# Four-bank transpose ring, with the MLP's PSUM banks folded into the Gram banks and extraction split 1:3 between vector and scalar engines

A Trainium2 kernel in raw Bass, reviewed for correctness before it was run.

## The reference

~~~python
import numpy as np
import jax
import jax.numpy as jnp
def _softmax(x, axis=-1):
    return jax.nn.softmax(x, axis=axis)
def _gelu(x):
    return jax.nn.gelu(x, approximate=True)
def _silu(x):
    return jax.nn.silu(x)
def _sigmoid(x):
    return jax.nn.sigmoid(x)
def _layernorm(x, axis=-1, eps=1e-05):
    m = jnp.mean(x, axis=axis, keepdims=True)
    v = jnp.var(x, axis=axis, keepdims=True)
    return (x - m) / jnp.sqrt(v + eps)
def _scatter_add(tgt, idx, src, axis=0):
    return tgt.at[idx].add(src)
def _segment_sum(src, seg, n):
    return jax.ops.segment_sum(src, seg, n)
kernel_name = 'mk_dlrm_tower_d1_rec_r8_13f8ab'
def setup_inputs(seed: int=0):
    np.random.seed(seed)
    _w = jnp.asarray
    def _rec_inputs():
        import jax
        import jax.numpy as jnp
        _tk = jax.random.key(seed)
        dense_ctx = jax.random.normal(jax.random.fold_in(_tk, 190), (2048, 16), jnp.float32)
        ids = jnp.stack([jax.random.randint(jax.random.fold_in(_tk, 200 + f), (2048,), 0, v, jnp.int32) for f, v in enumerate([125000, 1000, 1250, 1250, 12500, 1000, 12500, 1000, 1000, 1250, 1250, 12500, 12500, 1000, 12500, 12500, 1000, 1250, 1000, 1000, 1000, 1250, 1000, 12500, 1250, 1000, 12500])], axis=1)
        tbl_0 = 0.05 * jax.random.normal(jax.random.fold_in(_tk, 500 + 0), (125000, 128), jnp.float32)
        tbl_1 = 0.05 * jax.random.normal(jax.random.fold_in(_tk, 500 + 1), (1000, 128), jnp.float32)
        tbl_2 = 0.05 * jax.random.normal(jax.random.fold_in(_tk, 500 + 2), (1250, 128), jnp.float32)
        tbl_3 = 0.05 * jax.random.normal(jax.random.fold_in(_tk, 500 + 3), (1250, 128), jnp.float32)
        tbl_4 = 0.05 * jax.random.normal(jax.random.fold_in(_tk, 500 + 4), (12500, 128), jnp.float32)
        tbl_5 = 0.05 * jax.random.normal(jax.random.fold_in(_tk, 500 + 5), (1000, 128), jnp.float32)
        tbl_6 = 0.05 * jax.random.normal(jax.random.fold_in(_tk, 500 + 6), (12500, 128), jnp.float32)
        tbl_7 = 0.05 * jax.random.normal(jax.random.fold_in(_tk, 500 + 7), (1000, 128), jnp.float32)
        tbl_8 = 0.05 * jax.random.normal(jax.random.fold_in(_tk, 500 + 8), (1000, 128), jnp.float32)
        tbl_9 = 0.05 * jax.random.normal(jax.random.fold_in(_tk, 500 + 9), (1250, 128), jnp.float32)
        tbl_10 = 0.05 * jax.random.normal(jax.random.fold_in(_tk, 500 + 10), (1250, 128), jnp.float32)
        tbl_11 = 0.05 * jax.random.normal(jax.random.fold_in(_tk, 500 + 11), (12500, 128), jnp.float32)
        tbl_12 = 0.05 * jax.random.normal(jax.random.fold_in(_tk, 500 + 12), (12500, 128), jnp.float32)
        tbl_13 = 0.05 * jax.random.normal(jax.random.fold_in(_tk, 500 + 13), (1000, 128), jnp.float32)
        tbl_14 = 0.05 * jax.random.normal(jax.random.fold_in(_tk, 500 + 14), (12500, 128), jnp.float32)
        tbl_15 = 0.05 * jax.random.normal(jax.random.fold_in(_tk, 500 + 15), (12500, 128), jnp.float32)
        tbl_16 = 0.05 * jax.random.normal(jax.random.fold_in(_tk, 500 + 16), (1000, 128), jnp.float32)
        tbl_17 = 0.05 * jax.random.normal(jax.random.fold_in(_tk, 500 + 17), (1250, 128), jnp.float32)
        tbl_18 = 0.05 * jax.random.normal(jax.random.fold_in(_tk, 500 + 18), (1000, 128), jnp.float32)
        tbl_19 = 0.05 * jax.random.normal(jax.random.fold_in(_tk, 500 + 19), (1000, 128), jnp.float32)
        tbl_20 = 0.05 * jax.random.normal(jax.random.fold_in(_tk, 500 + 20), (1000, 128), jnp.float32)
        tbl_21 = 0.05 * jax.random.normal(jax.random.fold_in(_tk, 500 + 21), (1250, 128), jnp.float32)
        tbl_22 = 0.05 * jax.random.normal(jax.random.fold_in(_tk, 500 + 22), (1000, 128), jnp.float32)
        tbl_23 = 0.05 * jax.random.normal(jax.random.fold_in(_tk, 500 + 23), (12500, 128), jnp.float32)
        tbl_24 = 0.05 * jax.random.normal(jax.random.fold_in(_tk, 500 + 24), (1250, 128), jnp.float32)
        tbl_25 = 0.05 * jax.random.normal(jax.random.fold_in(_tk, 500 + 25), (1000, 128), jnp.float32)
        tbl_26 = 0.05 * jax.random.normal(jax.random.fold_in(_tk, 500 + 26), (12500, 128), jnp.float32)
        _rk = jax.random.fold_in(_tk, 7)
        W_top1 = 0.0521996 * jax.random.normal(jax.random.fold_in(_tk, 801), (367, 512), jnp.float32)
        W_top2 = 0.0441942 * jax.random.normal(jax.random.fold_in(_tk, 802), (512, 256), jnp.float32)
        W_top3 = 0.0625 * jax.random.normal(jax.random.fold_in(_tk, 803), (256, 1), jnp.float32)
        b_top1 = jnp.zeros((512,), jnp.float32)
        b_top2 = jnp.zeros((256,), jnp.float32)
        return (dense_ctx, ids, tbl_0, tbl_1, tbl_2, tbl_3, tbl_4, tbl_5, tbl_6, tbl_7, tbl_8, tbl_9, tbl_10, tbl_11, tbl_12, tbl_13, tbl_14, tbl_15, tbl_16, tbl_17, tbl_18, tbl_19, tbl_20, tbl_21, tbl_22, tbl_23, tbl_24, tbl_25, tbl_26, W_top1, b_top1, W_top2, b_top2, W_top3)
    dense_ctx, ids, tbl_0, tbl_1, tbl_2, tbl_3, tbl_4, tbl_5, tbl_6, tbl_7, tbl_8, tbl_9, tbl_10, tbl_11, tbl_12, tbl_13, tbl_14, tbl_15, tbl_16, tbl_17, tbl_18, tbl_19, tbl_20, tbl_21, tbl_22, tbl_23, tbl_24, tbl_25, tbl_26, W_top1, b_top1, W_top2, b_top2, W_top3 = _rec_inputs()
    def _L0_rec_setup():
        import jax, jax.numpy as jnp
        import numpy as np
        def _tri_indices(num_feas):
            return np.array([i * num_feas + j for j in range(1, num_feas) for i in range(j)], dtype=np.int32)
        key = jax.random.key(seed)
        batch, num_feas, embed_dim = (2048, 27, 128)
        inputs = jax.random.normal(key, (batch, num_feas, embed_dim), dtype=jnp.float32)
        return {'inputs': inputs, 'num_feas': num_feas}
    _L0_rec_all = _L0_rec_setup()
    _L0_rec_in = {k: v for k, v in _L0_rec_all.items() if k in ()}
    del _L0_rec_all
    return {'dense_ctx': dense_ctx, 'ids': ids, 'tbl_0': tbl_0, 'tbl_1': tbl_1, 'tbl_2': tbl_2, 'tbl_3': tbl_3, 'tbl_4': tbl_4, 'tbl_5': tbl_5, 'tbl_6': tbl_6, 'tbl_7': tbl_7, 'tbl_8': tbl_8, 'tbl_9': tbl_9, 'tbl_10': tbl_10, 'tbl_11': tbl_11, 'tbl_12': tbl_12, 'tbl_13': tbl_13, 'tbl_14': tbl_14, 'tbl_15': tbl_15, 'tbl_16': tbl_16, 'tbl_17': tbl_17, 'tbl_18': tbl_18, 'tbl_19': tbl_19, 'tbl_20': tbl_20, 'tbl_21': tbl_21, 'tbl_22': tbl_22, 'tbl_23': tbl_23, 'tbl_24': tbl_24, 'tbl_25': tbl_25, 'tbl_26': tbl_26, 'W_top1': W_top1, 'b_top1': b_top1, 'W_top2': W_top2, 'b_top2': b_top2, 'W_top3': W_top3}
def reference(dense_ctx, ids, tbl_0, tbl_1, tbl_2, tbl_3, tbl_4, tbl_5, tbl_6, tbl_7, tbl_8, tbl_9, tbl_10, tbl_11, tbl_12, tbl_13, tbl_14, tbl_15, tbl_16, tbl_17, tbl_18, tbl_19, tbl_20, tbl_21, tbl_22, tbl_23, tbl_24, tbl_25, tbl_26, W_top1, b_top1, W_top2, b_top2, W_top3):
    import jax
    import jax.numpy as jnp
    def _L0_rec_ref(inputs, num_feas):
        import jax, jax.numpy as jnp
        import numpy as np
        def _tri_indices(num_feas):
            return np.array([i * num_feas + j for j in range(1, num_feas) for i in range(j)], dtype=np.int32)
        dot = jnp.einsum('bnd,bmd->bnm', inputs, inputs)
        idx = jnp.asarray(_tri_indices(num_feas))
        flat = dot.reshape(inputs.shape[0], num_feas * num_feas)
        return flat[:, idx]
    e = jnp.stack([tbl_0[ids[:, 0]], tbl_1[ids[:, 1]], tbl_2[ids[:, 2]], tbl_3[ids[:, 3]], tbl_4[ids[:, 4]], tbl_5[ids[:, 5]], tbl_6[ids[:, 6]], tbl_7[ids[:, 7]], tbl_8[ids[:, 8]], tbl_9[ids[:, 9]], tbl_10[ids[:, 10]], tbl_11[ids[:, 11]], tbl_12[ids[:, 12]], tbl_13[ids[:, 13]], tbl_14[ids[:, 14]], tbl_15[ids[:, 15]], tbl_16[ids[:, 16]], tbl_17[ids[:, 17]], tbl_18[ids[:, 18]], tbl_19[ids[:, 19]], tbl_20[ids[:, 20]], tbl_21[ids[:, 21]], tbl_22[ids[:, 22]], tbl_23[ids[:, 23]], tbl_24[ids[:, 24]], tbl_25[ids[:, 25]], tbl_26[ids[:, 26]]], axis=1)
    z = _L0_rec_ref(e, 27)
    z = z.reshape(z.shape[0], -1)
    h = jnp.concatenate([z, dense_ctx], axis=1)
    h = jnp.maximum(h @ W_top1 + b_top1, 0.0)
    h = jnp.maximum(h @ W_top2 + b_top2, 0.0)
    y = h @ W_top3
    return y
_drawn_inputs = setup_inputs
def setup_inputs(seed=0):
    import zlib
    import numpy as np
    out = dict(_drawn_inputs(seed))
    spreads = {'b_top1': (0.0, 0.1), 'b_top2': (0.0, 0.1)}
    factors = {}
    for name, (base, spread) in spreads.items():
        noise = np.random.default_rng([zlib.crc32(name.encode()), seed]).standard_normal(out[name].shape)
        drawn = base * np.exp(spread * noise) if base else spread * noise
        out[name] = jnp.asarray(drawn.astype(out[name].dtype))
    for name, factor in factors.items():
        out[name] = (out[name] * factor).astype(out[name].dtype)
    return out
~~~

## The kernel before

This version passed the check below.

~~~python
from contextlib import ExitStack
import concourse.bass as bass
from concourse import mybir
F32 = mybir.dt.float32
F32R = mybir.dt.float32r
I32 = mybir.dt.int32
ALU = mybir.AluOpType
ACT = mybir.ActivationFunctionType
P = 128
BATCH, NF, D = 2048, 27, 128
DENSE = 16
H1, H2 = 512, 256
ROWS = 1000
ONEHOT = [1, 5, 7, 8, 13, 16]
GATHERED = [f for f in range(NF) if f not in ONEHOT]
FEATURE = GATHERED + ONEHOT
TILES = BATCH // P
PAIRS = TILES // 2
PB = 2 * P
SLOTS = 32
Q = P // SLOTS
GW = (Q - 1) * SLOTS + NF
HALF = NF // 2
NB = HALF + 1
KT = -(-NB // Q)
BANK = 512
GPB = BANK // P
CB = 2
CHUNKS = P // (Q * GPB * CB)
O1, O2 = H1 // P, H2 // P
LAST_R, LAST_T = HALF // KT, HALF % KT
DENSE_P = SLOTS * LAST_R + HALF
NX, NGATH = len(ONEHOT), len(GATHERED)
RT = -(-ROWS // P)
GROUP = 3
NG = NGATH // GROUP
GROUPS = [list(range(GROUP * g, GROUP * (g + 1) if g < NG - 1 else NGATH)) for g in range(NG)]
OHB = 3 if NX % 3 == 0 else 4
def ring_order():
    order = []
    for g in range(max(NG, NX)):
        order += [("A", g)] * (g < NG) + [("X", g)] * (g < NX)
    return order + [("B", g) for g in range(NG)]
def k_rows(t):
    return P if t <= LAST_T else SLOTS * LAST_R
RING = ring_order()
SELECTS = 4
EARLY = 3
NR = len(RING)
A_END = NR - NG
assert NR % 2 == 0 and NX % OHB == 0
def build(nc, dense_t, ids, ids_t, low_half, tables, w1, b1, w2, b2, w3, out):
    with ExitStack() as ctx:
        def sb(name, shape, dt=F32):
            return ctx.enter_context(nc.sbuf_tensor(name, shape, dt))
        def psum(name, shape):
            return ctx.enter_context(nc.psum_tensor(name, shape, F32))
        def sem(name):
            return ctx.enter_context(nc.semaphore(name))
        ident = sb("ident", [P, P])
        idx = [sb(f"idx{h}", [P, NF], I32) for h in range(2)]
        e = [sb(f"e{h}", [P, NGATH, D]) for h in range(2)]
        eT = sb("eT", [P, 2, P, SLOTS])
        row_i = sb("row_i", [P, RT], I32)
        row_f = sb("row_f", [P, RT])
        ids_x = sb("ids_x", [P, NX, PB], I32)
        raw = [sb(f"raw{n}", [P, RT, D]) for n in range(2)]
        hi = sb("hi", [P, NX, RT, D], F32R)
        lo = sb("lo", [P, NX, RT, D], F32R)
        oh = [sb(f"oh{n}", [P, RT, PB], F32R) for n in range(OHB)]
        z = sb("z", [P, 2, KT, PB])
        from_low = sb("from_low", [P, KT], I32)
        w1_sb = sb("w1_sb", [P, KT, H1])
        w2_sb = sb("w2_sb", [P, O1, H2])
        w3_sb = sb("w3_sb", [P, O2])
        b1_sb = sb("b1_sb", [P, O1])
        b2_sb = sb("b2_sb", [P, O2])
        h1 = sb("h1", [P, O1, PB])
        h2 = sb("h2", [P, O2, PB])
        y = sb("y", [1, P + BATCH])
        ring_ps = [psum(f"ring_ps{n}", [P, BANK // P, P]) for n in range(2)]
        gram_ps = [psum(f"gram_ps{n}", [P, CB, BANK]) for n in range(2)]
        mlp_ps = [psum(f"mlp_ps{n}", [P, 2, PB]) for n in range(2)]
        s_w = sem("weights_loaded")
        s_b = sem("biases_loaded")
        s_raw = [sem(f"raw{n}_loaded") for n in range(2)]
        s_split = sem("table_split")
        s_hi = sem("table_high_part")
        s_dense = sem("dense_loaded")
        s_ids = [sem(f"ids{h}_loaded") for h in range(2)]
        s_idx = sem("ids_x_loaded")
        s_gath = [[sem(f"gathered{h}_{g}") for g in range(NG)] for h in range(2)]
        s_sgo = sem("ids_load_begun")
        s_go = sem("gather_begun")
        s_zero = sem("pads_zeroed")
        s_id0 = sem("ident_zeroed")
        s_ident = sem("ident_ready")
        s_row = sem("row_numbers")
        s_rowf = sem("row_numbers_float")
        s_oh = sem("onehot_ready")
        s_ring = sem("ring_bank_filled")
        s_ev = sem("ring_bank_evacuated")
        s_gram = sem("gram_chunk_ready")
        s_extv = sem("gram_chunk_extracted_by_vector")
        s_exta = sem("gram_chunk_extracted_by_scalar")
        s_vgo = sem("selection_begun")
        s_mask = sem("mask_loaded")
        s_sel = sem("z_part_selected")
        s_l1 = sem("layer1_bank_ready")
        s_h1 = sem("h1_bank_ready")
        s_l2 = sem("layer2_ready")
        s_h2 = sem("h2_ready")
        s_l3 = sem("layer3_ready")
        s_y = sem("y_ready")
        s_out = sem("out_stored")
        zin = z[:, 1]
        dense_rows = zin[DENSE_P:DENSE_P + DENSE, LAST_T, :]
        def rows_of(k):
            return min(P, ROWS - k * P)
        def place(h):
            return P * (1 - h)
        def extract(copy, quads, c, h):
            n = CHUNKS * h + c
            b0 = place(h) + c * CB * GPB * Q
            samples = z[:, :, :, b0:b0 + CB * GPB * Q].rearrange("p v t (g q) -> p q g v t", q=Q)
            products = gram_ps[n % 2][:, :, :].rearrange("p a (g c) -> p (a g) c", c=P)
            for q in quads:
                own = products[SLOTS * q:SLOTS * q + NF, :, q * NF:(q + 1) * NF]
                for r in range(LAST_R + 1):
                    nt = min(KT, HALF - KT * r)
                    pairs = bass.AP(own.tensor, own.offset + KT * r,
                                    [list(own.ap[0]), list(own.ap[1]), [HALF + 1, 2], [1, nt]])
                    copy(samples[SLOTS * r:SLOTS * r + NF, q, :, :, 0:nt], pairs)
                last = copy(samples[SLOTS * LAST_R:SLOTS * LAST_R + HALF, q, :, 1, LAST_T],
                            products[SLOTS * q:SLOTS * q + HALF, :, q * NF + HALF])
            return last
        print("SBUF left", nc.sbuf_bytes_remaining)
        block = ctx.enter_context(nc.Block())
        @block.sync
        def _(sp):
            def load_ids(h, tile):
                sp.dma_start(idx[h][:, :], ids[bass.ds(tile * P, P), :]).then_inc(s_ids[h], 16)
            def gathers_done(h, i):
                for g in reversed(range(NG)):
                    sp.wait_ge(s_gath[h][g], 16 * len(GROUPS[g]) * (i + 1))
                    if g == NG - 1:
                        nc.sync.sem_inc(s_sgo, 1)
            def load_ids_x(i):
                sp.dma_start(ids_x[:, :, :], ids_t[:, bass.ds(i * PB, PB)].partition_broadcast(P)).then_inc(s_idx, 16)
            load_ids(0, 0)
            load_ids(1, 1)
            load_ids_x(0)
            sp.dma_start(from_low[:, :], low_half).then_inc(s_mask, 16)
            for u, f in enumerate(ONEHOT):
                if u >= 2:
                    sp.wait_ge(s_split, u - 1)
                full = ROWS // P
                sp.dma_start(raw[u % 2][:, 0:full, :],
                             tables[f][0:full * P, :].rearrange("(k p) d -> p k d", p=P)).then_inc(s_raw[u % 2], 16)
                sp.dma_start(raw[u % 2][0:ROWS - full * P, full, :],
                             tables[f][full * P:ROWS, :]).then_inc(s_raw[u % 2], 16)
            sp.wait_ge(s_zero, 2)
            sp.dma_start(dense_rows[:, P:PB], dense_t[:, 0:P]).then_inc(s_dense, 16)
            with sp.Fori(1, PAIRS) as i:
                gathers_done(0, i - 1)
                load_ids(0, 2 * i)
                sp.wait_ge(s_oh, NX * i)
                load_ids_x(i)
                gathers_done(1, i - 1)
                load_ids(1, 2 * i + 1)
                sp.wait_ge(s_l1, 2 * i)
                sp.dma_start(dense_rows, dense_t[:, bass.ds(i * PB - P, PB)]).then_inc(s_dense, 16)
            sp.wait_ge(s_l1, 2 * PAIRS)
            sp.dma_start(dense_rows[:, 0:P], dense_t[:, BATCH - P:BATCH]).then_inc(s_dense, 16)
            sp.wait_ge(s_y, PAIRS + 1)
            sp.dma_start(out.rearrange("b o -> o b"), y[:, P:P + BATCH]).then_inc(s_out, 16)
            sp.wait_ge(s_out, 16)
        @block.gpsimd
        def _(pool):
            def gather_tile(h, i, first=False):
                pool.wait_ge(s_ids[h], 16 * (i + 1))
                nc.gpsimd.sem_inc(s_go, 1)
                for g, group in enumerate(GROUPS):
                    if not first:
                        pool.wait_ge(s_ring, NR * (i - 1) + RING.index(("AB"[h], g)) + 1)
                        nc.gpsimd.sem_inc(s_go, 1)
                    for s in group:
                        f = FEATURE[s]
                        pool.indirect_dma_start(
                            out=e[h][:, s, :], out_offset=None, in_=tables[f],
                            in_offset=bass.IndirectOffsetOnAxis(ap=idx[h][:, f:f + 1], axis=0),
                        ).then_inc(s_gath[h][g], 16)
            nc.gpsimd.memset(ident[:, :], 0.0).then_inc(s_id0, 1)
            nc.gpsimd.iota(row_i[:, :], pattern=[[P, RT]], base=0, channel_multiplier=1).then_inc(s_row, 1)
            pool.wait_ge(s_id0, 1)
            nc.gpsimd.affine_select(out=ident[:, :], in_=ident[:, :], compare_op=ALU.not_equal, fill=1.0,
                                    base=0, pattern=[[-1, P]], channel_multiplier=1).then_inc(s_ident, 1)
            gather_tile(0, 0, True)
            gather_tile(1, 0, True)
            with pool.Fori(1, PAIRS) as i:
                gather_tile(0, i)
                gather_tile(1, i)
        @block.tensor
        def _(pe):
            def fill(n, i, first):
                kind, g = RING[n]
                if not (first and n < 2):
                    pe.wait_ge(s_ev, NR * i + n - 1)
                if kind == "X":
                    pe.wait_ge(s_oh, NX * i + g + 1)
                    for k in range(RT):
                        rows = rows_of(k)
                        for part in (hi, lo):
                            last = nc.tensor.matmul(
                                ring_ps[n % 2][:, 0:2, :].rearrange("d a b -> d (a b)"),
                                part[0:rows, g, k, :], oh[g % OHB][0:rows, k, :],
                                start=(k == 0 and part is hi), stop=(k == RT - 1 and part is lo))
                else:
                    h = "AB".index(kind)
                    pe.wait_ge(s_gath[h][g], 16 * len(GROUPS[g]) * (i + 1))
                    for k, s in enumerate(GROUPS[g]):
                        last = nc.tensor.transpose(ring_ps[n % 2][:, k, :], e[h][:, s, :], ident[:, :])
                last.then_inc(s_ring, 1)
            def gram_tile(h, i, first=False):
                pe.wait_ge(s_ev, NR * i + (A_END if h == 0 else NR))
                for c in range(CHUNKS):
                    n = CHUNKS * h + c
                    if not (first and n < 2):
                        pe.wait_ge(s_extv, 2 * CHUNKS * i + n - 1)
                        pe.wait_ge(s_exta, 2 * CHUNKS * i + n - 1)
                    for k in range(CB * GPB):
                        b = (c * CB * GPB + k) * Q
                        col = (k % GPB) * P
                        slots = eT[:, h, b:b + Q, :].rearrange("d q s -> d (q s)")[:, 0:GW]
                        last = nc.tensor.matmul(gram_ps[n % 2][0:GW, k // GPB, col:col + Q * NF], slots,
                                                eT[:, h, b:b + Q, 0:NF], start=True, stop=True)
                    last.then_inc(s_gram, 1)
            def layer1(m, half, cols):
                for o in range(2 * half, 2 * half + 2):
                    for t in range(KT):
                        last = nc.tensor.matmul(mlp_ps[half][:, o % 2, cols],
                                                w1_sb[0:k_rows(t), t, o * P:(o + 1) * P],
                                                zin[0:k_rows(t), t, cols],
                                                start=(t == 0), stop=(t == KT - 1))
                last.then_inc(s_l1, 1)
            def layer2(m, cols):
                pe.wait_ge(s_h1, 2 * (m + 1))
                for o in range(O2):
                    for k in range(O1):
                        last = nc.tensor.matmul(mlp_ps[0][:, o, cols], w2_sb[:, k, o * P:(o + 1) * P],
                                                h1[:, k, cols], start=(k == 0), stop=(k == O1 - 1))
                last.then_inc(s_l2, 1)
            def layer3(m, cols):
                pe.wait_ge(s_h2, m + 1)
                for k in range(O2):
                    last = nc.tensor.matmul(mlp_ps[1][0:1, 0, cols], w3_sb[:, k:k + 1], h2[:, k, cols],
                                            start=(k == 0), stop=(k == O2 - 1))
                last.then_inc(s_l3, 1)
            def step_b(i, first=False):
                cols = slice(0, PB)
                for g in range(EARLY):
                    fill(A_END + g, i, False)
                pe.wait_ge(s_sel, SELECTS * (2 * i + 1))
                pe.wait_ge(s_dense, 16 * (i + 1))
                if not first:
                    pe.wait_ge(s_h2, i)
                layer1(i, 0, cols)
                if not first:
                    pe.wait_ge(s_y, i)
                layer1(i, 1, cols)
                for g in range(EARLY, NG):
                    fill(A_END + g, i, False)
                layer2(i, cols)
            pe.wait_ge(s_ident, 1)
            for n in range(A_END):
                fill(n, 0, True)
            pe.wait_ge(s_zero, 2)
            gram_tile(0, 0, True)
            pe.wait_ge(s_w, 2 * 16)
            pe.wait_ge(s_b, 3 * 16)
            step_b(0, True)
            with pe.Fori(1, PAIRS) as i:
                gram_tile(1, i - 1)
                for n in range(A_END):
                    fill(n, i, False)
                layer3(i - 1, slice(0, PB))
                gram_tile(0, i)
                step_b(i)
            gram_tile(1, PAIRS - 1)
            layer3(PAIRS - 1, slice(0, PB))
            tail = slice(0, P)
            pe.wait_ge(s_sel, SELECTS * TILES)
            pe.wait_ge(s_dense, 16 * (PAIRS + 1))
            layer1(PAIRS, 0, tail)
            pe.wait_ge(s_y, PAIRS)
            layer1(PAIRS, 1, tail)
            layer2(PAIRS, tail)
            layer3(PAIRS, tail)
        @block.scalar
        def _(act):
            def evacuate(n, i):
                kind, g = RING[n]
                act.wait_ge(s_ring, NR * i + n + 1)
                if kind == "X":
                    nc.scalar.copy(eT[:, :, :, NGATH + g], ring_ps[n % 2][:, 0:2, :]).then_inc(s_ev, 1)
                else:
                    h, s, ns = "AB".index(kind), GROUPS[g][0], len(GROUPS[g])
                    nc.scalar.copy(eT[:, h, :, s:s + ns].rearrange("d b s -> d s b"),
                                   ring_ps[n % 2][:, 0:ns, :]).then_inc(s_ev, 1)
            def extract_tile(h, i):
                for c in range(CHUNKS):
                    act.wait_ge(s_gram, CHUNKS * (2 * i + h) + c + 1)
                    extract(nc.scalar.copy, (2, 3), c, h).then_inc(s_exta, 1)
            def output(m, samples, cols):
                act.wait_ge(s_l3, m + 1)
                nc.scalar.copy(y[:, samples], mlp_ps[1][0:1, 0, cols]).then_inc(s_y, 1)
            def evacuate_b(i):
                for n in range(A_END, NR):
                    evacuate(n, i)
            act.dma_start(b1_sb[:, :], b1).then_inc(s_b, 16)
            act.dma_start(b2_sb[:, :], b2).then_inc(s_b, 16)
            act.dma_start(w3_sb[:, :], w3).then_inc(s_b, 16)
            act.dma_start(w1_sb[:, :, :], w1).then_inc(s_w, 16)
            act.dma_start(w2_sb[:, :, :], w2.rearrange("(k p) o -> p k o", p=P)).then_inc(s_w, 16)
            for n in range(A_END):
                evacuate(n, 0)
            act.wait_ge(s_zero, 2)
            extract_tile(0, 0)
            evacuate_b(0)
            with act.Fori(1, PAIRS) as i:
                act.wait_ge(s_l1, 2 * i)
                extract_tile(1, i - 1)
                for n in range(A_END):
                    evacuate(n, i)
                output(i - 1, bass.ds((i - 1) * PB, PB), slice(0, PB))
                extract_tile(0, i)
                evacuate_b(i)
            tail = slice(0, P)
            act.wait_ge(s_l1, 2 * PAIRS)
            extract_tile(1, PAIRS - 1)
            output(PAIRS - 1, slice(BATCH - PB, BATCH), slice(0, PB))
            output(PAIRS, slice(BATCH, BATCH + P), tail)
        @block.vector
        def _(dve):
            def onehot(u, i):
                for k in range(RT):
                    last = nc.vector.tensor_scalar(oh[u % OHB][0:rows_of(k), k, :], ids_x[0:rows_of(k), u, :],
                                                   row_f[0:rows_of(k), k:k + 1], None, ALU.is_equal)
                last.then_inc(s_oh, 1)
            def onehots(us, i, first=False):
                for u in us:
                    if u >= OHB:
                        dve.wait_ge(s_ring, NR * i + RING.index(("X", u - OHB)) + 1)
                    elif not first:
                        dve.wait_ge(s_ring, NR * (i - 1) + RING.index(("X", NX + u - OHB)) + 1)
                    onehot(u, i)
            def relu(out, ps, bias):
                return nc.vector.tensor_scalar(out, ps, bias, 0.0, ALU.add, ALU.max)
            def relu1(m, half, cols):
                dve.wait_ge(s_l1, 2 * m + half + 1)
                for o in range(2 * half, 2 * half + 2):
                    last = relu(h1[:, o, cols], mlp_ps[half][:, o % 2, cols], b1_sb[:, o:o + 1])
                last.then_inc(s_h1, 1)
            def relu2(m, cols):
                dve.wait_ge(s_l2, m + 1)
                for o in range(O2):
                    last = relu(h2[:, o, cols], mlp_ps[0][:, o, cols], b2_sb[:, o:o + 1])
                last.then_inc(s_h2, 1)
            def extract_tile(h, i):
                for c in range(CHUNKS):
                    dve.wait_ge(s_gram, CHUNKS * (2 * i + h) + c + 1)
                    extract(nc.vector.tensor_copy, (0, 1), c, h).then_inc(s_extv, 1)
                    if (c + 1) % (CHUNKS // SELECTS) == 0:
                        select(h, i, c)
            def select(h, i, c):
                dve.wait_ge(s_extv, CHUNKS * (2 * i + h) + c + 1)
                dve.wait_ge(s_exta, CHUNKS * (2 * i + h) + c + 1)
                nc.vector.sem_inc(s_vgo, 1)
                nb = P // SELECTS
                b0 = place(h) + (c + 1) * P // CHUNKS - nb
                for rows, nt in ((slice(0, SLOTS * LAST_R), KT), (slice(SLOTS * LAST_R, P), LAST_T)):
                    last = nc.vector.copy_predicated(
                        z[rows, 1, 0:nt, b0:b0 + nb],
                        from_low[rows, 0:nt].rearrange("p (t b) -> p t b", b=1).to_broadcast([rows.stop - rows.start, nt, nb]),
                        z[rows, 0, 0:nt, b0:b0 + nb])
                last.then_inc(s_sel, 1)
            dve.wait_ge(s_row, 1)
            nc.vector.tensor_copy(row_f[:, :], row_i[:, :]).then_inc(s_rowf, 1)
            nc.vector.memset(eT[:, :, :, NF:SLOTS], 0.0).then_inc(s_zero, 1)
            nc.vector.memset(z[:, :, :, :], 0.0).then_inc(s_zero, 1)
            def split(u):
                dve.wait_ge(s_raw[u % 2], 32 * (u // 2 + 1))
                full = ROWS // P
                for n, (rows, tiles) in enumerate([(P, slice(0, full)), (ROWS - full * P, slice(full, RT))]):
                    nc.vector.tensor_copy(hi[0:rows, u, tiles, :], raw[u % 2][0:rows, tiles, :]).then_inc(s_hi, 1)
                for n, (rows, tiles) in enumerate([(P, slice(0, full)), (ROWS - full * P, slice(full, RT))]):
                    dve.wait_ge(s_hi, 2 * u + n + 1)
                    last = nc.vector.tensor_tensor(lo[0:rows, u, tiles, :], raw[u % 2][0:rows, tiles, :],
                                                   hi[0:rows, u, tiles, :].bitcast(F32), ALU.subtract)
                last.then_inc(s_split, 1)
            dve.wait_ge(s_rowf, 1)
            dve.wait_ge(s_idx, 16)
            for u in range(NX):
                split(u)
                onehots([u], 0, True)
            dve.wait_ge(s_zero, 2)
            dve.wait_ge(s_mask, 16)
            extract_tile(0, 0)
            dve.wait_ge(s_b, 3 * 16)
            relu1(0, 0, slice(0, PB))
            relu1(0, 1, slice(0, PB))
            with dve.Fori(1, PAIRS) as i:
                dve.wait_ge(s_idx, 16 * (i + 1))
                onehots(range(2), i)
                relu2(i - 1, slice(0, PB))
                onehots(range(2, OHB), i)
                dve.wait_ge(s_l1, 2 * i)
                extract_tile(1, i - 1)
                onehots(range(OHB, NX), i)
                extract_tile(0, i)
                relu1(i, 0, slice(0, PB))
                relu1(i, 1, slice(0, PB))
            relu2(PAIRS - 1, slice(0, PB))
            tail = slice(0, P)
            dve.wait_ge(s_l1, 2 * PAIRS)
            extract_tile(1, PAIRS - 1)
            relu1(PAIRS, 0, tail)
            relu1(PAIRS, 1, tail)
            relu2(PAIRS, tail)
def kernel(**inputs):
    import numpy as np
    import concourse.bacc as bacc
    from concourse.bass_utils import run_bass_kernel_spmd
    nc = bacc.Bacc("TRN2", target_bir_lowering=False, num_devices=1)
    arrays = {}
    def dram(name, a):
        a = np.ascontiguousarray(a)
        arrays[name] = a
        return nc.dram_tensor(name, a.shape, mybir.dt.from_np(a.dtype), kind="ExternalInput").ap()
    w = np.asarray(inputs["W_top1"])
    def pair(a, b):
        fi, fj = sorted((FEATURE[a], FEATURE[b]))
        return w[fj * (fj - 1) // 2 + fi]
    w1 = np.zeros((P, KT, H1), w.dtype)
    low_half = np.zeros((P, KT), np.int32)
    for n in range(HALF):
        for i in range(NF):
            p, t = SLOTS * (n // KT) + i, n % KT
            low_half[p, t] = not n <= i <= n + HALF
            if i != n:
                w1[p, t] = pair(i, n if low_half[p, t] else n + HALF + 1)
    for i in range(HALF):
        w1[SLOTS * LAST_R + i, LAST_T] = pair(i, HALF)
    w1[DENSE_P:DENSE_P + DENSE, LAST_T] = w[NF * (NF - 1) // 2:]
    args = [
        dram("dense_t", np.asarray(inputs["dense_ctx"]).T),
        dram("ids", inputs["ids"]),
        dram("ids_t", np.asarray(inputs["ids"])[:, ONEHOT].T),
        dram("low_half", low_half),
        [dram(f"tbl_{f}", inputs[f"tbl_{f}"]) for f in range(NF)],
        dram("w1", w1),
        dram("b1", np.asarray(inputs["b_top1"]).reshape(O1, P).T),
        dram("w2", inputs["W_top2"]),
        dram("b2", np.asarray(inputs["b_top2"]).reshape(O2, P).T),
        dram("w3", np.asarray(inputs["W_top3"]).reshape(O2, P).T),
    ]
    out = nc.dram_tensor("out", (BATCH, 1), F32, kind="ExternalOutput").ap()
    build(nc, *args, out)
    r = run_bass_kernel_spmd(nc, [arrays], core_ids=[0])
    return r.results[0]["out"]
~~~

## The change

The change deepens the ring that feeds `eT` from two PSUM banks to four, so that transposes and one-hot matmuls can run further ahead of the scalar engine's evacuation. To pay for the two extra banks it drops `mlp_ps` and places the three MLP layers in the Gram banks: layer 1 in `gram_ps[0]`, layers 2 and 3 in the two banks of `gram_ps[1]`. The waits are moved to match, so that a Gram chunk waits for the MLP result it would overwrite and the reverse. Extraction is also rebalanced, with one quadrant on the vector engine and three on the scalar engine, and one-hot 2 moves after the odd tile's extraction, to join one-hots 3 to 5.

~~~diff
--- before.py
+++ after.py
@@ -29,8 +29,12 @@
 CHUNKS = P // (Q * GPB * CB)
 O1, O2 = H1 // P, H2 // P
 LAST_R, LAST_T = HALF // KT, HALF % KT
 DENSE_P = SLOTS * LAST_R + HALF
+RB = 4
+SELECTS = 4
+VQ = 1
+EARLY = 3
 NX, NGATH = len(ONEHOT), len(GATHERED)
 RT = -(-ROWS // P)
 GROUP = 3
 NG = NGATH // GROUP
@@ -43,13 +47,11 @@
     return order + [("B", g) for g in range(NG)]
 def k_rows(t):
     return P if t <= LAST_T else SLOTS * LAST_R
 RING = ring_order()
-SELECTS = 4
-EARLY = 3
 NR = len(RING)
 A_END = NR - NG
-assert NR % 2 == 0 and NX % OHB == 0
+assert NR % RB == 0 and NX % OHB == 0
 def build(nc, dense_t, ids, ids_t, low_half, tables, w1, b1, w2, b2, w3, out):
     with ExitStack() as ctx:
         def sb(name, shape, dt=F32):
             return ctx.enter_context(nc.sbuf_tensor(name, shape, dt))
@@ -77,11 +79,13 @@
         b2_sb = sb("b2_sb", [P, O2])
         h1 = sb("h1", [P, O1, PB])
         h2 = sb("h2", [P, O2, PB])
         y = sb("y", [1, P + BATCH])
-        ring_ps = [psum(f"ring_ps{n}", [P, BANK // P, P]) for n in range(2)]
+        ring_ps = [psum(f"ring_ps{n}", [P, BANK // P, P]) for n in range(RB)]
         gram_ps = [psum(f"gram_ps{n}", [P, CB, BANK]) for n in range(2)]
-        mlp_ps = [psum(f"mlp_ps{n}", [P, 2, PB]) for n in range(2)]
+        l1_ps = [gram_ps[0][:, n, :].rearrange("p (o b) -> p o b", o=2) for n in range(2)]
+        l2_ps = gram_ps[1][:, 0, :].rearrange("p (o b) -> p o b", o=2)
+        l3_ps = gram_ps[1][0:1, 1, 0:PB]
         s_w = sem("weights_loaded")
         s_b = sem("biases_loaded")
         s_raw = [sem(f"raw{n}_loaded") for n in range(2)]
         s_split = sem("table_split")
@@ -203,32 +207,36 @@
         @block.tensor
         def _(pe):
             def fill(n, i, first):
                 kind, g = RING[n]
-                if not (first and n < 2):
-                    pe.wait_ge(s_ev, NR * i + n - 1)
+                if not (first and n < RB):
+                    pe.wait_ge(s_ev, NR * i + n - RB + 1)
                 if kind == "X":
                     pe.wait_ge(s_oh, NX * i + g + 1)
                     for k in range(RT):
                         rows = rows_of(k)
                         for part in (hi, lo):
                             last = nc.tensor.matmul(
-                                ring_ps[n % 2][:, 0:2, :].rearrange("d a b -> d (a b)"),
+                                ring_ps[n % RB][:, 0:2, :].rearrange("d a b -> d (a b)"),
                                 part[0:rows, g, k, :], oh[g % OHB][0:rows, k, :],
                                 start=(k == 0 and part is hi), stop=(k == RT - 1 and part is lo))
                 else:
                     h = "AB".index(kind)
                     pe.wait_ge(s_gath[h][g], 16 * len(GROUPS[g]) * (i + 1))
                     for k, s in enumerate(GROUPS[g]):
-                        last = nc.tensor.transpose(ring_ps[n % 2][:, k, :], e[h][:, s, :], ident[:, :])
+                        last = nc.tensor.transpose(ring_ps[n % RB][:, k, :], e[h][:, s, :], ident[:, :])
                 last.then_inc(s_ring, 1)
             def gram_tile(h, i, first=False):
                 pe.wait_ge(s_ev, NR * i + (A_END if h == 0 else NR))
                 for c in range(CHUNKS):
                     n = CHUNKS * h + c
                     if not (first and n < 2):
                         pe.wait_ge(s_extv, 2 * CHUNKS * i + n - 1)
                         pe.wait_ge(s_exta, 2 * CHUNKS * i + n - 1)
+                    if n == 1 and not first:
+                        pe.wait_ge(s_y, i)
+                    if n == CHUNKS + 1:
+                        pe.wait_ge(s_h2, i + 1)
                     for k in range(CB * GPB):
                         b = (c * CB * GPB + k) * Q
                         col = (k % GPB) * P
                         slots = eT[:, h, b:b + Q, :].rearrange("d q s -> d (q s)")[:, 0:GW]
@@ -237,37 +245,35 @@
                     last.then_inc(s_gram, 1)
             def layer1(m, half, cols):
                 for o in range(2 * half, 2 * half + 2):
                     for t in range(KT):
-                        last = nc.tensor.matmul(mlp_ps[half][:, o % 2, cols],
+                        last = nc.tensor.matmul(l1_ps[half][:, o % 2, cols],
                                                 w1_sb[0:k_rows(t), t, o * P:(o + 1) * P],
                                                 zin[0:k_rows(t), t, cols],
                                                 start=(t == 0), stop=(t == KT - 1))
                 last.then_inc(s_l1, 1)
             def layer2(m, cols):
                 pe.wait_ge(s_h1, 2 * (m + 1))
                 for o in range(O2):
                     for k in range(O1):
-                        last = nc.tensor.matmul(mlp_ps[0][:, o, cols], w2_sb[:, k, o * P:(o + 1) * P],
+                        last = nc.tensor.matmul(l2_ps[:, o, cols], w2_sb[:, k, o * P:(o + 1) * P],
                                                 h1[:, k, cols], start=(k == 0), stop=(k == O1 - 1))
                 last.then_inc(s_l2, 1)
-            def layer3(m, cols):
+            def layer3(m, cols, chunks):
+                pe.wait_ge(s_extv, chunks)
+                pe.wait_ge(s_exta, chunks)
                 pe.wait_ge(s_h2, m + 1)
                 for k in range(O2):
-                    last = nc.tensor.matmul(mlp_ps[1][0:1, 0, cols], w3_sb[:, k:k + 1], h2[:, k, cols],
+                    last = nc.tensor.matmul(l3_ps[:, cols], w3_sb[:, k:k + 1], h2[:, k, cols],
                                             start=(k == 0), stop=(k == O2 - 1))
                 last.then_inc(s_l3, 1)
             def step_b(i, first=False):
                 cols = slice(0, PB)
                 for g in range(EARLY):
                     fill(A_END + g, i, False)
                 pe.wait_ge(s_sel, SELECTS * (2 * i + 1))
                 pe.wait_ge(s_dense, 16 * (i + 1))
-                if not first:
-                    pe.wait_ge(s_h2, i)
                 layer1(i, 0, cols)
-                if not first:
-                    pe.wait_ge(s_y, i)
                 layer1(i, 1, cols)
                 for g in range(EARLY, NG):
                     fill(A_END + g, i, False)
                 layer2(i, cols)
@@ -282,39 +288,38 @@
             with pe.Fori(1, PAIRS) as i:
                 gram_tile(1, i - 1)
                 for n in range(A_END):
                     fill(n, i, False)
-                layer3(i - 1, slice(0, PB))
+                layer3(i - 1, slice(0, PB), 2 * CHUNKS * i)
                 gram_tile(0, i)
                 step_b(i)
             gram_tile(1, PAIRS - 1)
-            layer3(PAIRS - 1, slice(0, PB))
+            layer3(PAIRS - 1, slice(0, PB), CHUNKS * TILES)
             tail = slice(0, P)
             pe.wait_ge(s_sel, SELECTS * TILES)
             pe.wait_ge(s_dense, 16 * (PAIRS + 1))
             layer1(PAIRS, 0, tail)
-            pe.wait_ge(s_y, PAIRS)
             layer1(PAIRS, 1, tail)
             layer2(PAIRS, tail)
-            layer3(PAIRS, tail)
+            layer3(PAIRS, tail, CHUNKS * TILES)
         @block.scalar
         def _(act):
             def evacuate(n, i):
                 kind, g = RING[n]
                 act.wait_ge(s_ring, NR * i + n + 1)
                 if kind == "X":
-                    nc.scalar.copy(eT[:, :, :, NGATH + g], ring_ps[n % 2][:, 0:2, :]).then_inc(s_ev, 1)
+                    nc.scalar.copy(eT[:, :, :, NGATH + g], ring_ps[n % RB][:, 0:2, :]).then_inc(s_ev, 1)
                 else:
                     h, s, ns = "AB".index(kind), GROUPS[g][0], len(GROUPS[g])
                     nc.scalar.copy(eT[:, h, :, s:s + ns].rearrange("d b s -> d s b"),
-                                   ring_ps[n % 2][:, 0:ns, :]).then_inc(s_ev, 1)
+                                   ring_ps[n % RB][:, 0:ns, :]).then_inc(s_ev, 1)
             def extract_tile(h, i):
                 for c in range(CHUNKS):
                     act.wait_ge(s_gram, CHUNKS * (2 * i + h) + c + 1)
-                    extract(nc.scalar.copy, (2, 3), c, h).then_inc(s_exta, 1)
+                    extract(nc.scalar.copy, range(VQ, Q), c, h).then_inc(s_exta, 1)
             def output(m, samples, cols):
                 act.wait_ge(s_l3, m + 1)
-                nc.scalar.copy(y[:, samples], mlp_ps[1][0:1, 0, cols]).then_inc(s_y, 1)
+                nc.scalar.copy(y[:, samples], l3_ps[:, cols]).then_inc(s_y, 1)
             def evacuate_b(i):
                 for n in range(A_END, NR):
                     evacuate(n, i)
             act.dma_start(b1_sb[:, :], b1).then_inc(s_b, 16)
@@ -358,19 +363,19 @@
                 return nc.vector.tensor_scalar(out, ps, bias, 0.0, ALU.add, ALU.max)
             def relu1(m, half, cols):
                 dve.wait_ge(s_l1, 2 * m + half + 1)
                 for o in range(2 * half, 2 * half + 2):
-                    last = relu(h1[:, o, cols], mlp_ps[half][:, o % 2, cols], b1_sb[:, o:o + 1])
+                    last = relu(h1[:, o, cols], l1_ps[half][:, o % 2, cols], b1_sb[:, o:o + 1])
                 last.then_inc(s_h1, 1)
             def relu2(m, cols):
                 dve.wait_ge(s_l2, m + 1)
                 for o in range(O2):
-                    last = relu(h2[:, o, cols], mlp_ps[0][:, o, cols], b2_sb[:, o:o + 1])
+                    last = relu(h2[:, o, cols], l2_ps[:, o, cols], b2_sb[:, o:o + 1])
                 last.then_inc(s_h2, 1)
             def extract_tile(h, i):
                 for c in range(CHUNKS):
                     dve.wait_ge(s_gram, CHUNKS * (2 * i + h) + c + 1)
-                    extract(nc.vector.tensor_copy, (0, 1), c, h).then_inc(s_extv, 1)
+                    extract(nc.vector.tensor_copy, range(VQ), c, h).then_inc(s_extv, 1)
                     if (c + 1) % (CHUNKS // SELECTS) == 0:
                         select(h, i, c)
             def select(h, i, c):
                 dve.wait_ge(s_extv, CHUNKS * (2 * i + h) + c + 1)
@@ -412,12 +417,11 @@
             with dve.Fori(1, PAIRS) as i:
                 dve.wait_ge(s_idx, 16 * (i + 1))
                 onehots(range(2), i)
                 relu2(i - 1, slice(0, PB))
-                onehots(range(2, OHB), i)
                 dve.wait_ge(s_l1, 2 * i)
                 extract_tile(1, i - 1)
-                onehots(range(OHB, NX), i)
+                onehots(range(2, NX), i)
                 extract_tile(0, i)
                 relu1(i, 0, slice(0, PB))
                 relu1(i, 1, slice(0, PB))
             relu2(PAIRS - 1, slice(0, PB))
~~~

## The check

The check is the build for the chip, then a run in the instruction-level simulator with its race detector on. The run must end, and the outputs must be finite and agree with the reference within bounds. The ways it can end:

A. it passes
B. a data race: two accesses to the same memory (SBUF, PSUM or DRAM) that nothing orders, a PSUM bank conflict among them
C. a semaphore race: a wait that different increments can meet, or an increment or clear that is not ordered with a wait and can change what the wait sees
D. deadlock or hang: instructions wait on each other for ever, whether the build finds the cycle, the simulator stops, or the run times out
E. NaN or inf turns up in an output or on the way
F. wrong values: finite, but they differ from the reference by more than the check allows
G. a read of memory that was never written or still holds another tile's data, or an access out of bounds
H. the build refuses the kernel: no space, an operand or instruction that the hardware rules do not allow, or a check of the builder such as low-precision accumulation
I. the chip stops the program with an error

## The review, before the run

Constants: NR = 20, A_END = 13, CHUNKS = 4, KT = 4, PAIRS = 8, RB = 4. PSUM holds 4 ring banks plus 2×2 Gram banks, which is exactly 8, so it fits.

**Ring.** Fill n reuses the bank of fill n−4, which is evacuated once `s_ev` reaches 20i+n−3. The code waits for `NR * i + n - RB + 1`, the same number. 20 % 4 = 0 keeps the bank mapping across trips. Safe.

**eT.** X evacuations write both halves. The scalar engine runs `extract_tile(1, i - 1)` first, so the odd tile's Gram is finished. Safe.

**Layer 1 in `gram_ps[0]`.**
- Its previous contents are chunk 2 of tile (0,i). `s_sel >= 4(2i+1)` follows select's waits on both extraction semaphores.
- The next writer is chunk 4. It comes after `layer2` in PE order, and `layer2` waits for `s_h1 >= 2(i+1)`. Safe.

**Layer 2 in `gram_ps[1]` bank 0.**
- Chunk 3 is extracted before `s_sel` releases layer 1.
- The next writer, chunk 5, waits `pe.wait_ge(s_h2, i + 1)`. Safe, the last `gram_tile(1, 7)` included.

**Layer 3 in `gram_ps[1]` bank 1, inside the loop.**
- Chunk 7 of the previous pair is extracted: `chunks` = 8i on both `s_extv` and `s_exta`.
- The scalar engine's read in `output(i-1)` raises `s_y` to i. Chunk 1 of `gram_tile(0, i)` waits `pe.wait_ge(s_y, i)`.
- That wait also orders the next `layer3` after the read. Safe for layer3(0) to layer3(7).

**Layer 3 in the tail.** No `gram_tile(0, 8)` stands between `layer3(PAIRS - 1, ...)` and `layer3(PAIRS, tail, ...)`. Both write `l3_ps`: the first columns 0:256, the second columns 0:128 of partition 0. Between them the scalar engine reads all 256 columns in `output(PAIRS - 1, ...)`, and only `s_y` = 8 announces that read.

PE's waits after layer3(7) are:
- `s_sel >= 64` comes from the vector engine, which knows of the scalar engine only up to `s_exta` = 64. That increment precedes `output(7)`.
- `s_dense >= 144` comes from SP, which waited on `s_l1 >= 16`.
- `s_h1 >= 18` and `s_h2 >= 9` come from relu1 and relu2, which wait only on `s_l1` and `s_l2`.
- `s_extv` and `s_exta >= 64` were already met before layer3(7).

None follows the read. The old tail had `pe.wait_ge(s_y, PAIRS)` before the second half of layer 1, and the change deletes it because layer 1 no longer shares that bank. It was also the only order for layer 3's reuse. The sole remaining tail waiter on `s_y` is SP, at 9. So the scalar read and the PE write of the same bank and quadrant are unordered. In time the read probably comes first, because two layers and two relus lie between, so values would look right. A detector that goes by semaphore order should still report it.

**Deadlock.** relu2(i−1) precedes `extract_tile(1, i-1)` on the vector engine, so chunk 5's `s_h2` wait is met. One-hots 2 to 5 come after that extraction. X2 to X5 wait for them only after the odd Gram is done. `output(i-1)` precedes `extract_tile(0, i)`, so `s_y` arrives for chunk 1. No cycle found.

**Extraction split.** `range(VQ)` and `range(VQ, Q)` cover quadrants 0 and 1 to 3. The engines read different quadrants of a bank and write different sample columns of `z`. Safe.

**Shapes and written bits.** `l1_ps` and `l2_ps` are [128, 2, 256] views of one bank, and accumulation groups run one after another. Gram matmuls are single start/stop. The tail reads only the columns it wrote. Numerics are unchanged.

Least trusted: `layer3(PAIRS, tail, CHUNKS * TILES)` against `output(PAIRS - 1, ...)`.

A 8%, B 84%, C 2%, D 2%, E 0.5%, F 1%, G 1%, H 1%, I 0.5%

Forecast: B.

## The result

The version failed with a data race.

~~~text
PsumBankConflict: PSUM bank conflict (core 0): PE WRITE(gram_ps1) and the earlier Activation READ(gram_ps1) both use PSUM bank 7, partitions 0-31, and nothing orders them: the earlier instruction is Activation instruction #1133 and engine PE is only synchronized with Activation instructions through #1132. Two engines may not access one 2048-byte PSUM bank within the same 32-partition quadrant at the same time, reads included and whether or not their bytes overlap (here partitions 0-0 on Activation and 0-0 on PE): the bank is one single-ported RAM per partition and the hardware does not arbitrate. On trn2 the NEFF runs to completion and NRT reports TRAINIUM_NC_ERROR_TYPE_PSUM_COLLISION (NRT_EXEC_COMPLETED_WITH_ERR, code 1004), a colliding read can return corrupted data and a colliding Activation or DVE write is mostly dropped; measured for every pairing of a PE write, an Activation read or write and a DVE read or write in one block, clean across quadrants and across banks. Order the two with a semaphore wait, or put them on different banks. (neuron-cc's scheduler fences such pairs, in a pass concourse does not run; Tile serializes the accesses to each PSUM bank.)
Prior Instruction I-1623 : ACT TensorCopy wait:S[layer3_ready]>=8 out=[dt.float32@y_set+1792:[[2176, 1], [1, 256]]] in=[dt.float32@gram_ps1_set+512:[[1024, 1], [1, 256]]]  update:S[y_ready]++1
Current Instruction I-1189 :  PE Matmult wait:S[h2_ready]>=9 out=[dt.float32@gram_ps1_set+512:[[1024, 1], [1, 128]]] in=[dt.float32@h2_set:[[512, 128], [1, 128]], dt.float32@w3_sb_set:[[2, 128], [1, 1]]] start_tensor_calc=True stop_tensor_calc=False tile_size=(128, 32) tile_position=(0, 0) 
~~~

## The repair

A later version passed the same check. Against the failing version:

~~~diff
--- before.py
+++ after.py
@@ -300,6 +300,7 @@
             layer1(PAIRS, 0, tail)
             layer1(PAIRS, 1, tail)
             layer2(PAIRS, tail)
+            pe.wait_ge(s_y, PAIRS)
             layer3(PAIRS, tail, CHUNKS * TILES)
         @block.scalar
         def _(act):
~~~

## Why

The fault is in the tail of the PE program, after the `Fori`. Folding the MLP banks into the Gram banks put layer 3 in `l3_ps = gram_ps[1][0:1, 1, 0:PB]`. The tail calls `layer3` twice on it, and no `gram_tile(0, ...)` stands between the calls.

The order of events:

1. `layer3(PAIRS - 1, slice(0, PB), CHUNKS * TILES)` fills 256 columns and raises `s_l3` to 8.
2. The scalar engine passes `act.wait_ge(s_l3, m + 1)` in `output(PAIRS - 1, ...)`, reads those columns and raises `s_y` to 8.
3. PE runs the tail's layers 1 and 2, then `layer3(PAIRS, tail, CHUNKS * TILES)` writes columns 0 to 127 of the same place.

Nothing makes step 3 wait for the read in step 2. Only `s_y` = 8 announces that read, and no PE wait asks for it. The `s_sel` wait (64) and the waits on `s_extv` and `s_exta` (64) stop at the last extraction, which stands before `output(PAIRS - 1, ...)` in the scalar program. The waits for `s_h1` = 18 and `s_h2` = 9 come from vector work that waits on `s_l1` and `s_l2`. `s_dense` = 144 comes from SP after `s_l1` = 16.

The message fits. The Activation instruction waits `S[layer3_ready]>=8` and writes `y_set+1792`, which is `BATCH - PB`, so it is `output(PAIRS - 1, ...)`. The PE instruction waits `S[h2_ready]>=9`, writes 128 columns and has `start_tensor_calc=True`, so it is the first matmul of the tail's `layer3`. Both address `gram_ps1_set+512`. With four ring banks and two in `gram_ps[0]` declared first, the second bank of `gram_ps[1]` is bank 7, as reported. PE is one Activation instruction short, through #1132 where the read is #1133. That agrees with its newest knowledge being the last extraction copy.

Inside the loop the same reuse is ordered. `gram_tile(0, i)` follows `layer3(i - 1, ...)`, and its chunk 1 does `pe.wait_ge(s_y, i)`. PE runs in order, so the next `layer3` inherits that wait.

Before the change, the tail had `pe.wait_ge(s_y, PAIRS)` ahead of `layer1(PAIRS, 1, tail)`. It guarded `mlp_ps[1]`, which layer 1's second half and layer 3 shared, so it also covered the later `layer3`. Once layer 1 had moved to `gram_ps[0]`, layer 1 no longer needed the wait, but the second `layer3` still did.

The repair is one line, `pe.wait_ge(s_y, PAIRS)` before the tail's `layer3`. `s_y` reaches 8 only when `output(PAIRS - 1, ...)` has completed. The ninth increment needs `s_l3` = 9, which this `layer3` itself produces, so no other increment can satisfy the wait. It cannot hang either, because the output waits for `s_l3` = 8, raised earlier in PE order. This is a real ordering edge on the accused pair, so it cures the fault rather than silencing the report. The repair has no other lines, so the ring, the extraction split and the one-hot order of the failing version are unchanged in the later version that passed.

The evidence does not settle whether any value in the failing run was wrong, since only the report is shown and no outputs.

## On a chip

Potentially: the PSUM page of the Trainium skill says that a TensorE write and a ScalarE read of one bank and quadrant at the same time raise `PSUM_COLLISION` and can corrupt the read, and a write that came before the read would replace half the logits about to be copied to `y`. From the code an actual overlap looks unlikely, because two layers and two relus lie between the two accesses while the scalar engine has only one copy to do. No chip run is shown.

## The review in hindsight

The review forecast B and named the exact pair, `layer3(PAIRS, tail, CHUNKS * TILES)` against `output(PAIRS - 1, ...)`. The deciding step was treating the tail as its own case after closing the loop: "No `gram_tile(0, 8)` stands between `layer3(PAIRS - 1, ...)` and `layer3(PAIRS, tail, ...)`." It had just found that the loop's order rests on chunk 1 of that tile, so its absence pointed straight at the gap.

It then listed each remaining PE wait and asked how far into the scalar program each one reaches. The finding that `s_exta` = 64 stops just before the read agrees with the tool's #1132 against #1133. It also traced the loss to the deleted `pe.wait_ge(s_y, PAIRS)` and explained why deleting it could look justified. Its judgement that timing alone would probably keep the values right did not mislead it, because it kept time apart from semaphore order.

## What to carry to other kernels

When buffers move to other banks, list every later use that each deleted wait was covering, since engine order carries a wait forward to instructions far below it. Then check each peeled prologue and tail apart from the loop: an order that the loop gets from one of its own steps is missing where that step is not repeated. For each reuse of a PSUM bank, name the semaphore value that the last reader on each other engine raises and find the wait that puts the writer after it; a long stretch of work in between is not an order.
